# A change to a kernel

A Trainium2 kernel in raw Bass. Each change is traced through the code before it is run; then its result is given, and at the end why.

## The inputs

From the reference program:

~~~python
kernel_name = 'mk_adaln_ffn_d2_seqx_r4_cb9d26'
~~~

The reference program's inputs, by name, type and shape:

~~~text
x: float32 [4, 512, 256]
cond_8: float32 [4, 8]
L0_cond_weight: float32 [8, 256, 256]
L0_cond_mask: float32 [256, 256]
L0_cond_bias: float32 [256]
L0_ffn_router_w: float32 [8, 256]
L0_ffn_expert_weights: float32 [8, 256, 256]
L1_cond_W_base: float32 [256, 256]
L1_cond_b_base: float32 [256]
L1_cond_As: float32 [8, 16, 256]
L1_cond_Bs: float32 [8, 256, 16]
L1_ffn_gate_w: float32 [256, 8]
L1_ffn_exp_gate: float32 [8, 256, 352]
L1_ffn_exp_up: float32 [8, 256, 352]
L1_ffn_exp_down: float32 [8, 352, 256]
L1_ffn_sh_gate: float32 [2, 256, 352]
L1_ffn_sh_up: float32 [2, 256, 352]
L1_ffn_sh_down: float32 [2, 352, 256]
~~~

## The kernel

This version passes the check below. Parts that the changes do not touch are left out, as marked.

~~~python
from contextlib import ExitStack
import concourse.bass as bass
from concourse import mybir
ALU = mybir.AluOpType
ACT = mybir.ActivationFunctionType
AX = mybir.AxisListType
F32 = mybir.dt.float32
F16 = mybir.dt.float16
I32 = mybir.dt.int32
P = 128
HI, LO = 0, 1
PASSES = ((HI, HI), (LO, HI), (HI, LO))
# ... lines 13 to 22 left out
def build_program(nc, cond_row, cond_er, xT, x, wc, mask, bias0, router, w0, wbase, bias1, lora_a, lora_b,
                  gate, w1, out):
    _, KT, N = xT.shape
    D = KT * P
    B = cond_er.shape[1]
    G = wc.shape[1]
    E = gate.shape[2]
    S = N // B
    NT = N // P
    TPB = S // P
# ... lines 33 to 37 left out
    FS = [min(P, F - P * f) for f in range(FT)]
    SHARED = NEXP - E
    FLAT = NEXP * WE
    NP = NT
    PIECE = FLAT // NP
    K_TOP = 2
    TILES = (N * K_TOP + E * (P - 1)) // P
    PAD = E // 2
    LOOPS = (TILES - 5) // 2
    TWO = NT // 2
    SF = SHARED * F
    REST = SF % P
# ... lines 50 to 63 stand in the diff
        def sem(name):
            return ctx.enter_context(nc.semaphore(name))
        def flat(ap):
            return ap.rearrange("p a b -> p (a b)")
        xrow = sb("xrow", [P, NT, ROW], F16)
        hs = sb("hs", [P, 2, KT, N], F16)
        x1 = sb("x1", [P, NT, D], F32)
        w1s = sb("w1s", [P, 2, FLAT], F16)
        wls = sb("wls", [P, B, 2, KT, D], F16)
        rs = sb("rs", [P, 2, 2, KT, E], F16)
        rin = sb("rin", [P, 2, KT, E], F32)
        ycol = sb("ycol", [P, B * G], F32)
        ercol = sb("ercol", [P, B], F32)
        b_in = sb("b_in", [P, 2, KT], F32)
        b_sc = sb("b_sc", [P, 2, KT], F32)
        ident = sb("ident", [P, P], F32)
# ... lines 80 to 86 stand in the diff
        t2 = sb("t2", [P, NT, E], F32)
        lg = sb("lg", [P, NT, E], F32)
        ex = sb("ex", [P, NT, E], F32)
        oh1 = sb("oh1", [P, NT, E], F32)
        oh2 = sb("oh2", [P, NT, E], F32)
        coef = sb("coef", [P, NT, E], F32)
        sel16 = sb("sel16", [P, 2 * NT, E], F16)
        st = sb("st", [P, 9, NT], F32)
        M1, K1, M2, SUM, S2, REC, BIAS, W1, W2 = (st[:, i, :] for i in range(9))
        cnt = sb("cnt", [P, E], I32)
        scan = sb("scan", [P, 2, PAD + E], F32)
        base = sb("base", [P, E], F32)
        idx = sb("idx", [P, 2, NT], I32)
        tef = sb("tef", [1, TILES], F32)
        te = sb("te", [1, TILES], I32)
# ... lines 102 to 109 stand in the diff
        wbs = sb("wbs", [P, B, 2, KT, D], F16, first)
        mask_in = sb("mask_in", [P, KT * D], F32, first)
        wacc = sb("wacc", [P, B, KT * D], F32, first)
        first.close()
        second = ExitStack()
        piece = sb("piece", [P, 2, PIECE], F32, second)
# ... lines 116 to 122 left out
        sil = sb("sil", [P, 2, S], F32)
        prod = sb("prod", [P, 2, S], F32)
        rows = sb("rows", [P, 2, ROW], F16)
        rT = sb("rT", [P, 2, 2, KT, P], F16)
        ract = sb("ract", [P, 2, 2, F], F16)
        aT = sb("aT", [P, 2, FT, 2, P], F16)
# ... lines 129 to 135 stand in the diff
        x_in = [w1s[:, hl, FLAT - 4 * KT * PW - (n + 1) * 2 * KT * S:FLAT - 4 * KT * PW - n * 2 * KT * S].bitcast(F32)
                .rearrange("p (k w) -> p k w", k=KT) for hl in range(2) for n in range(2)]
        YW = 2 * K_TOP * TPB * D
        yg = [yg0[:]] + [w1s[:, HI, FLAT - (n + 1) * YW:FLAT - n * YW].bitcast(F32)
                         .rearrange("p (k t d) -> p k t d", k=K_TOP, t=TPB) for n in range(B - 1)]
        diag_at = FLAT - 4 * KT * PW - 4 * KT * S - 2 * 2 * G * P
        diag = w1s[:, HI, diag_at:diag_at + 2 * 2 * G * P].bitcast(F32).rearrange("p (b g m) -> p b g m", b=2, g=G)
        bank = [ctx.enter_context(nc.psum_tensor(f"bank{i}", [P, 512], F32)) for i in range(8)]
        bank16 = [b[:].bitcast(F16) for b in bank]
        names = (
            "s_y",
            "s_mask",
# ... lines 148 to 154 stand in the diff
            "s_warm",
            "s_diag",
            "s_wbp",
            "s_wacc",
# ... lines 159 to 180 left out
            "s_pclo",
# ... lines 182 to 187 left out
            "s_trhi",
            "s_trlo",
            "s_rt",
            "s_rows",
# ... lines 192 to 198 stand in the diff
            "s_ahi",
            "s_alo",
            "s_dn",
            "s_acc",
            "s_ra",
# ... lines 204 to 219 left out
        )
        sm = {n: sem(n) for n in names}
        s_wc = [sem(f"s_wc{c}") for c in range(4)]
        s_xin = [sem(f"s_xin{c}") for c in range(B)]
# ... lines 224 to 230 stand in the diff
        block = ctx.enter_context(nc.Block())
        def w_gu(hl, k, g, f):
            full = SF - REST
            o = k * 2 * SF + (g * full + f * P if f < ST - 1 else 2 * full)
            return w1s[:, hl, o:o + (P if f < ST - 1 else 2 * REST)]
# ... lines 236 to 238 left out
        def chunk(c, hl):
            return xs[:, c * TPB:(c + 1) * TPB, hl].rearrange("p t k n -> p k t n")
        def side(i):
            return (i + i // EARLY) % 2
        def h_bank(i):
            return bank[(i + 4) % 6 if i < B * KT else 4 + i % 2]
        def turned():
            return bank[6][:, 0:2 * D].rearrange("p (t k n) -> p t k n", t=2, k=KT)
        def known(i):
            return not isinstance(i, int) or 0 <= i < TILES
        def again(i):
            return not isinstance(i, int) or i >= 2
        def landed(i, par):
            return i * 8 + (16 - 8 * par)
        def run_tiles(eng, step, ahead):
            for s in range(-2, 3):
                step(s, s % 2)
            pairs = (TILES - 3 - ahead) // 2
            with eng.Fori(0, pairs) as j:
                step(j * 2 + 3, 1)
                step(j * 2 + 4, 0)
            for s in range(3 + 2 * pairs, TILES + 1):
                step(s, s % 2)
        @block.sync
        def _(sp):
            sp.dma_start(ycol[:], cond_row.partition_broadcast(P).rearrange("p a n -> p (a n)")).then_inc(sm["s_y"], 16)
            for i in range(4):
                sp.dma_start(wc_in[:, 2 * i:2 * i + 2, :], wc[:, 2 * i:2 * i + 2, :]).then_inc(s_wc[i], 16)
            sp.dma_start(mask_in[:], mask).then_inc(sm["s_mask"], 16)
            sp.dma_start(b_in[:, 0], bias0).then_inc(sm["s_small"], 16)
            sp.dma_start(b_in[:, 1], bias1).then_inc(sm["s_small"], 16)
            sp.dma_start(rin[:, 0], router).then_inc(sm["s_small"], 16)
            sp.dma_start(rin[:, 1], gate).then_inc(sm["s_small"], 16)
            sp.dma_start(ercol[:], cond_er).then_inc(sm["s_small"], 16)
            for c in range(B):
                sp.dma_start(x_in[c], xT[:, :, c * S:(c + 1) * S]).then_inc(s_xin[c], 16)
            for c in range(B):
                sp.dma_start(w0_in[c], w0[:, :, c * PW:(c + 1) * PW]).then_inc(s_w0in[c], 16)
            sp.wait_ge(sm["s_wacc"], 3)
            sp.wait_ge(sm["s_wbp"], 1)
            sp.dma_start(x1[:], x).then_inc(sm["s_xm"], 16)
            sp.wait_ge(sm["s_h"], B * KT)
# ... lines 281 to 316 stand in the diff
                sp.wait_ge(sm["s_acc"], t + 2)
                sp.wait_ge(sm["s_cmb"], t + 2)
                sp.dma_start(out[:, t:t + 2], x1[:, t:t + 2]).then_inc(sm["s_out"], 16)
            sp.wait_ge(sm["s_out"], 16 * TWO)
        @block.gpsimd
        def _(pool):
            done = [0]
            def link(ins):
                done[0] += 1
                ins.then_inc(sm["s_pool"], 1)
                pool.wait_ge(sm["s_pool"], done[0])
# ... lines 328 to 336 stand in the diff
            nc.gpsimd.memset(scan[:], 0.0)
            nc.gpsimd.memset(sel16[:], 0.0)
            link(nc.gpsimd.memset(ones16[:], 1.0))
            nc.gpsimd.affine_select(out=ident16[:], in_=ones16[:], compare_op=ALU.is_equal, fill=0.0, base=0,
                                    pattern=[[-1, P]], channel_multiplier=1)
            nc.gpsimd.affine_select(out=before[:], in_=ones16[:], compare_op=ALU.is_gt, fill=0.0, base=0,
                                    pattern=[[1, P]], channel_multiplier=-1).then_inc(sm["s_const"], 1)
# ... lines 344 to 350 left out
                pool.wait_ge(sm["s_w0sc"], j + 1)
                nc.gpsimd.tensor_tensor(w0s[:, LO, :, j * PW:(j + 1) * PW], w0_in[j],
                                        w0s[:, HI, :, j * PW:(j + 1) * PW], ALU.subtract).then_inc(sm["s_w0lo"], 1)
            for i in range(NP):
# ... lines 355 to 379 stand in the diff
                    pool.wait_ge(sm["s_acc"], (c + 1) * TPB)
                pool.wait_ge(sm["s_scaled"], t + 1)
                nc.gpsimd.tensor_tensor(x1[:, t], x1[:, t], yg[c][:, 0, q], ALU.add).then_inc(sm["s_add1"], 1)
        @block.scalar
        def _(act):
            def h_hi(layer, c):
                act.wait_ge(sm["s_bsc"], 1)
                for o in range(KT):
                    i = layer * B * KT + c * KT + o
                    act.wait_ge(sm["s_h"], i + 1)
                    nc.scalar.activation(hs[:, HI, o, c * S:(c + 1) * S], h_bank(i)[:], ACT.Identity,
# ... lines 391 to 435 left out
                nc.scalar.activation(x1[:, t], x1[:, t], ACT.Identity, bias=BIAS[:, t:t + 1]).then_inc(sm["s_bias"], 1)
            def tr_hi(m):
                act.wait_ge(sm["s_tr"], m + 1)
                nc.scalar.activation(xs[:, 2 * m:2 * m + 2, HI], turned(), ACT.Copy, scale=SX).then_inc(sm["s_trhi"], 1)
# ... lines 440 to 446 stand in the diff
                nc.scalar.activation(w1s[:, HI, i * PIECE:(i + 1) * PIECE], piece[:, i % 2], ACT.Copy,
                                     scale=SW).then_inc(sm["s_pchi"], 1)
                act.wait_ge(sm["s_pchi"], i + 1)
                nc.scalar.activation(piece[:, i % 2], piece[:, i % 2], ACT.Copy, scale=SW).then_inc(sm["s_pcsc"], 1)
            def wl_hi(b):
                act.wait_ge(sm["s_wlf"], b + 1)
                nc.scalar.activation(flat(wls[:, b, HI]), wl[:, b % 2], ACT.Copy).then_inc(sm["s_wlhi"], 1)
# ... lines 454 to 476 left out
            def shared_act(i):
                c, f, p = i // ST, i % ST, side(i)
                M = SR[f]
                gate = bank[2 * p][0:P] if f < ST - 1 else bank[2 * p][REST:2 * REST]
# ... lines 481 to 493 left out
                if f == 0 and c >= 2:
                    act.wait_ge(sm["s_dn"], (c - 1) * TPB)
                nc.scalar.activation(acts[0:M, c % 2, f, HI], prod[0:M, p], ACT.Copy).then_inc(sm["s_ahi"], 1)
            for i in range(EARLY):
                shared_act(i)
                if i == ST + 1:
                    exps(2, slice(0, NT), 1.0 / (SH1 * SW))
            def step(s, par):
                i, q = s + 1, 1 - par
                if known(i):
                    act.wait_ge(sm["s_rg"], i + 1)
                    if again(i):
                        act.wait_ge(sm["s_rprod"], i - 1)
                    nc.scalar.activation(sil[:, q, 0:F], bank[2 * q][:, 0:F], ACT.Silu,
                                         scale=1.0 / (SH1 * SW)).then_inc(sm["s_rsil"], 1)
                    act.wait_ge(sm["s_rprod"], i + 1)
                    if again(i):
                        act.wait_ge(sm["s_rc"], i - 1)
                    nc.scalar.activation(ract[:, q, HI], prod[:, q, 0:F], ACT.Copy).then_inc(sm["s_rhi"], 1)
                i = s - 1
                if known(i):
                    act.wait_ge(sm["s_rd"], i + 1)
                    if again(i):
                        act.wait_ge(s_put[q], landed(i - 2, q))
                    nc.scalar.activation(yb[:, q], bank[6 + q][:, 0:D], ACT.Copy).then_inc(sm["s_ry"], 1)
            act.wait_ge(sm["s_prod"], EARLY)
            run_tiles(act, step, 1)
            act.wait_ge(sm["s_rprod"], TILES)
            for i in range(EARLY, B * ST):
                shared_act(i)
                for c in SCALED.get(i, ()):
                    act.wait_ge(s_yg[c], 16 * K_TOP)
# ... lines 526 to 530 left out
        def _(dve):
            done = [0]
            def link(ins):
                done[0] += 1
                ins.then_inc(sm["s_dve"], 1)
                dve.wait_ge(sm["s_dve"], done[0])
            def h_lo(layer, c):
                for o in range(KT):
                    i = layer * B * KT + c * KT + o
                    dve.wait_ge(sm["s_hhi"], i + 1)
                    nc.vector.scalar_tensor_tensor(hs[:, LO, o, c * S:(c + 1) * S], h_bank(i)[:],
                                                   b_sc[:, layer, o:o + 1], hs[:, HI, o, c * S:(c + 1) * S],
                                                   ALU.add, ALU.subtract).then_inc(sm["s_hlo"], 1)
            def masked(b):
                src = bank[7][:] if b == 3 else wacc[:, b]
                nc.vector.scalar_tensor_tensor(wacc[:, b], src, SWB, mask_in[:], ALU.mult,
                                               ALU.mult).then_inc(sm["s_wacc"], 1)
# ... lines 548 to 553 left out
            for g in range(G):
                if g % 2 == 0:
                    dve.wait_ge(s_wc[g // 2], 16)
                for b in range(2):
                    y = ycol[:, b * G + g:b * G + g + 1]
                    if g == 0:
                        ins = nc.vector.tensor_scalar(wacc[:, b], wc_in[:, g], y, None, ALU.mult)
                    else:
                        dve.wait_ge(sm["s_dve"], done[0] - 1)
                        ins = nc.vector.scalar_tensor_tensor(wacc[:, b], wc_in[:, g], y, wacc[:, b], ALU.mult, ALU.add)
                    ins.then_inc(sm["s_dve"], 1)
# ... lines 565 to 571 left out
            nc.vector.tensor_scalar(b_sc[:, 1], b_in[:, 1], SH1, None, ALU.mult).then_inc(sm["s_bsc"], 1)
            wb_lo(0)
            dve.wait_ge(sm["s_rsp"], 1)
            nc.vector.scalar_tensor_tensor(rs[:, :, LO].rearrange("p a k e -> p a (k e)"),
                                           rin[:].rearrange("p a k e -> p a (k e)"), SW,
                                           rs[:, :, HI].rearrange("p a k e -> p a (k e)"),
                                           ALU.mult, ALU.subtract).then_inc(sm["s_rsp"], 1)
# ... lines 579 to 613 left out
            def shares0(half, tiles):
# ... lines 615 to 626 left out
                nc.vector.scalar_tensor_tensor(BIAS[:, tiles], S2[:, tiles], SH0 * SW, SUM[:, tiles], ALU.mult,
                                               ALU.mult).then_inc(sm["s_r0"], 1)
            def take_logits(layer, half, tiles):
                dve.wait_ge(sm["s_log"], 4 if layer else half + 1)
                at = bank[6 + layer][:, tiles.start * E:tiles.stop * E].rearrange("p (t e) -> p t e", e=E)
                ins = nc.vector.tensor_copy(lg[:, tiles], at)
                ins.then_inc(sm["s_lg"], 1)
# ... lines 634 to 636 left out
            dve.wait_ge(sm["s_const"], 1)
# ... lines 638 to 642 left out
            def tr_lo(m):
                dve.wait_ge(sm["s_trhi"], m + 1)
                nc.vector.scalar_tensor_tensor(xs[:, 2 * m:2 * m + 2, LO], turned(), SX, xs[:, 2 * m:2 * m + 2, HI],
                                               ALU.mult, ALU.subtract).then_inc(sm["s_trlo"], 1)
            def lora_scaled(b):
                if b >= 2:
                    dve.wait_ge(sm["s_lora"], b - 1)
                nc.vector.tensor_scalar(lbw[:, b % 2], lb[:], ercol[:, b:b + 1], LORA_SCALE * SWC, ALU.mult,
                                        ALU.mult).then_inc(sm["s_lbw"], 1)
            def wl_sum(b):
                dve.wait_ge(sm["s_lora"], b + 1)
                nc.vector.scalar_tensor_tensor(wl[:, b % 2], wb_in[:], SWC, bank[7][:], ALU.mult,
                                               ALU.add).then_inc(sm["s_wlf"], 1)
# ... lines 656 to 663 left out
            for m in range(TWO):
# ... lines 665 to 668 left out
                for j in range(PAIRS):
                    n = 2 * (m * PAIRS + j)
                    for h in range(2):
                        e = 2 * j + h
                        for a in range(2):
# ... lines 674 to 678 left out
                            nc.vector.scalar_tensor_tensor(x1[:, t], bank[(n + a) % 4][:, h * D:(h + 1) * D],
                                                           coef[:, t, e:e + 1], x1[:, t], ALU.mult,
                                                           ALU.add).then_inc(sm["s_comb"], 1)
# ... lines 682 to 698 left out
            def shares1():
                dve.wait_ge(sm["s_exp"], 3)
                link(nc.vector.tensor_tensor(t1[:], oh1[:], oh2[:], ALU.add))
                link(nc.vector.tensor_tensor(t1[:], ex[:], t1[:], ALU.mult))
                link(nc.vector.tensor_reduce(S2, t1[:], AX.X, ALU.add))
                link(nc.vector.reciprocal(REC, S2))
                link(nc.vector.tensor_scalar(REC, REC, 1.0 / (SA * SW), None, ALU.mult))
                link(nc.vector.tensor_tensor(coef[:], t1[:], each(REC, ALL), ALU.mult))
                link(nc.vector.tensor_tensor(t1[:], oh1[:], coef[:], ALU.mult))
                link(nc.vector.tensor_reduce(W1, t1[:], AX.X, ALU.add))
                link(nc.vector.tensor_tensor(t1[:], oh2[:], coef[:], ALU.mult))
                nc.vector.tensor_reduce(W2, t1[:], AX.X, ALU.add).then_inc(sm["s_w1"], 1)
                dve.wait_ge(sm["s_w1"], 1)
            def groups():
                dve.wait_ge(sm["s_rank"], 1)
                link(nc.vector.tensor_scalar(cnt[:], bank[6][:, NT * E:NT * E + E], float(P - 1), None, ALU.add))
                link(nc.vector.tensor_scalar(cnt[:], cnt[:], 7, None, ALU.arith_shift_right))
                link(nc.vector.tensor_copy(scan[:, 0, PAD:], cnt[:]))
                for i, d in enumerate((1, 2, 4)):
                    a, b = scan[:, i % 2], scan[:, (i + 1) % 2]
                    link(nc.vector.tensor_tensor(b[:, PAD:], a[:, PAD:], a[:, PAD - d:PAD - d + E], ALU.add))
                upto = scan[:, 1, PAD:]
                link(nc.vector.tensor_tensor(base[:], upto, cnt[:], ALU.subtract))
            def slots():
                rank = bank[6][:, 0:NT * E].rearrange("p (t e) -> p t e", t=NT)
                link(nc.vector.scalar_tensor_tensor(t2[:], per_expert(base[:]), float(P), rank, ALU.mult, ALU.add))
                link(nc.vector.tensor_tensor(t1[:], oh1[:], t2[:], ALU.mult))
# ... lines 726 to 732 stand in the diff
                link(nc.vector.tensor_reduce(tef[:], tile_no[:], AX.X, ALU.add))
                link(nc.vector.tensor_scalar(tef[:], tef[:], float(E - 1), float(WE), ALU.min, ALU.mult))
                link(nc.vector.tensor_scalar(te[:], tef[:], float(SHARED * WE), None, ALU.add))
                for n, first_tile in enumerate((2, 3, 5, 6)):
                    tiles = te[:, first_tile:first_tile + 2 * LOOPS - 1:2]
                    ins = nc.vector.tensor_copy(te4[:, :, n], tiles)
                ins.then_inc(sm["s_idx"], 1)
            def combine(t):
                c, q = t // TPB, t % TPB
                dve.wait_ge(sm["s_add1"], t + 1)
                nc.vector.scalar_tensor_tensor(x1[:, t], yg[c][:, 1, q], W2[:, t:t + 1], x1[:, t],
                                               ALU.mult, ALU.add).then_inc(sm["s_cmb"], 1)
            def shared_dve(i):
                c, f, p = i // ST, i % ST, side(i)
                M = SR[f]
                up = bank[2 * p + 1][0:M] if f < ST - 1 else bank[2 * p][0:M]
# ... lines 749 to 752 left out
                nc.vector.scalar_tensor_tensor(prod[0:M, p], up, SA / (SH1 * SW), sil[0:M, p], ALU.mult,
                                               ALU.mult).then_inc(sm["s_prod"], 1)
# ... lines 755 to 759 left out
            def accumulate(c, tiles=()):
                if c == B - 1:
                    dve.wait_ge(sm["s_cmb"], NT)
                for q in range(TPB):
                    t = c * TPB + q
                    dve.wait_ge(sm["s_dn"], t + 1)
                    nc.vector.scalar_tensor_tensor(x1[:, t], bank[4 + q][:, 0:D], 1.0 / (SA * SW), x1[:, t],
                                                   ALU.mult, ALU.add).then_inc(sm["s_acc"], 1)
# ... lines 768 to 770 left out
            for i in range(EARLY):
# ... lines 772 to 774 left out
                    largest(ALL)
                    second(ALL)
                    nc.vector.tensor_copy(sel16[:, NT:], t1[:]).then_inc(sm["s_sel"], 1)
                if i == 4:
# ... lines 779 to 785 stand in the diff
            def step(s, par):
                i, q = s - 1, 1 - par
                if known(i):
                    dve.wait_ge(sm["s_rc"], i + 1)
                    if again(i):
                        dve.wait_ge(sm["s_rd"], i - 1)
                    n = FT - 1
                    nc.vector.tensor_copy(aT[:, q, 0:n].rearrange("p f a n -> p (f a n)").bitcast(F32),
                                          bank[5][:, 0:n * P])
                    nc.vector.tensor_copy(aT[0:FS[n], q, n].rearrange("p a n -> p (a n)").bitcast(F32),
                                          bank[5][0:FS[n], n * P:FT * P]).then_inc(sm["s_rcx"], 1)
                i = s + 2
                if known(i):
                    dve.wait_ge(sm["s_ra"], i + 1)
                    if again(i):
                        dve.wait_ge(sm["s_ru"], i - 1)
                    nc.vector.tensor_copy(rT[:, par].rearrange("p a k n -> p (a k n)").bitcast(F32),
                                          bank[4][:, 0:D]).then_inc(sm["s_rx"], 1)
                i = s + 1
                if known(i):
                    dve.wait_ge(sm["s_ru"], i + 1)
                    dve.wait_ge(sm["s_rsil"], i + 1)
                    nc.vector.scalar_tensor_tensor(prod[:, q, 0:F], bank[2 * q + 1][:, 0:F], SA / (SH1 * SW),
                                                   sil[:, q, 0:F], ALU.mult, ALU.mult).then_inc(sm["s_rprod"], 1)
                    dve.wait_ge(sm["s_rhi"], i + 1)
                    nc.vector.tensor_tensor(ract[:, q, LO], prod[:, q, 0:F], ract[:, q, HI],
                                            ALU.subtract).then_inc(sm["s_rlo"], 1)
            dve.wait_ge(sm["s_ahi"], EARLY)
            run_tiles(dve, step, 2)
            shares1()
            t = 0
            for i in range(EARLY, B * ST):
                shared_dve(i)
                if i in DOWN:
                    accumulate(DOWN[i], range(TPB))
                    t = TPB
                elif TPB <= t < 2 * TPB:
# ... lines 823 to 829 left out
        def _(pe):
            def group(out_ap, terms, s=None):
                for i, (l, r) in enumerate(terms):
                    mm = nc.tensor.matmul(out_ap, l, r, start=(i == 0), stop=(i == len(terms) - 1))
                if s is not None:
                    mm.then_inc(sm[s], 1)
                return mm
            pe.wait_ge(sm["s_warm"], 1)
            for _ in range(WARM):
                nc.tensor.matmul(bank[0][:], warm[:, 0:P], warm[:], start=True, stop=True)
            for g in range(G):
                if g % 2 == 0:
                    pe.wait_ge(s_wc[g // 2], 16)
                for b in range(2):
                    if b == 1 or g < G2:
                        pe.wait_ge(sm["s_diag"], 2 * g + b + 1)
                        mm = nc.tensor.matmul(bank[6 + b][:], diag[:, b, g], wc_in[:, g], start=(g == 0),
                                              stop=(g == (G - 1 if b else G2 - 1)))
            mm.then_inc(sm["s_wbp"], 1)
# ... lines 849 to 857 left out
            def logits(layer, c):
                pe.wait_ge(sm["s_hlo"], (layer * B + c + 1) * KT)
                for t in range(c * TPB, (c + 1) * TPB):
                    mm = group(bank[6 + layer][:, t * E:(t + 1) * E],
                               [(hs[:, a, k, t * P:(t + 1) * P], rs[:, layer, b, k, :])
                                for k in range(KT) for a, b in PASSES])
                if c % 2 == 1:
                    mm.then_inc(sm["s_log"], 1)
# ... lines 866 to 874 left out
            def lora(b):
# ... lines 876 to 878 left out
                for k in range(KT):
                    mm = nc.tensor.matmul(bank[7][:, k * D:(k + 1) * D], la[:, k * P:(k + 1) * P], lbw[:, b % 2],
                                          start=True, stop=True)
                mm.then_inc(sm["s_lora"], 1)
            def transposes(m):
# ... lines 884 to 889 left out
                for a in range(2):
                    for k in range(KT):
                        o = (a * KT + k) * P
                        mm = nc.tensor.transpose(bank[6][:, o:o + P], x1[:, 2 * m + a, k * P:(k + 1) * P], ident[:])
                mm.then_inc(sm["s_tr"], 1)
            def token_rows(c, tiles):
                for t in range(c * TPB + tiles[0], c * TPB + tiles[1] + 1):
                    if t >= c * TPB + 2:
                        pe.wait_ge(sm["s_rows"], t - 1)
                    for a in range(2):
                        for k in range(KT):
                            o = (a * KT + k) * P
                            mm = nc.tensor.transpose(bank16[4 + t % 2][:, o:o + P], hs[:, a, k, t * P:(t + 1) * P],
                                                     ident16[:])
                    mm.then_inc(sm["s_rt"], 1)
            def layer1_input(c):
                pe.wait_ge(sm["s_trlo"], (c + 1) * TPB // 2)
                pe.wait_ge(sm["s_wllo"], c + 1)
                if c >= 1:
                    pe.wait_ge(sm["s_rows"], c * TPB)
                project(1, c)
            for m in range(TWO):
                for j in range(PAIRS):
# ... lines 913 to 916 left out
                    for a in range(2):
# ... lines 918 to 921 left out
                        group(bank[n % 4][:], [(hs[:, x, k, t * P:(t + 1) * P], w0s[:, y, k, j * PW:(j + 1) * PW])
# ... lines 923 to 943 left out
            def down(c, parts=(range(ST),)):
                for part in parts:
                    pe.wait_ge(sm["s_alo"], c * ST + part[-1] + 1)
                    for q in range(TPB):
# ... lines 948 to 954 stand in the diff
                            for n, (a, b) in enumerate(PASSES):
                                mm = nc.tensor.matmul(bank[4 + q][:, 0:D],
                                                      acts[0:SR[f], c % 2, f, a, q * P:(q + 1) * P], w_dn(b, f),
                                                      start=(f == 0 and n == 0), stop=(f == ST - 1 and n == 2))
                        if part[-1] == ST - 1:
                            mm.then_inc(sm["s_dn"], 1)
            def gate_up(i, between=None):
                c, f, p = i // ST, i % ST, side(i)
                if i == 0:
                    pe.wait_ge(sm["s_pclo"], -(-SHARED * WE // PIECE))
# ... lines 965 to 968 left out
                for g in range(2 if f < ST - 1 else 1):
                    if g and between is not None:
                        transposes(between)
                    mm = group(bank[2 * p + g][0:P if f < ST - 1 else 2 * REST],
                               [(w_gu(a, k, g, f), hs[:, b, k, c * S:(c + 1) * S])
                                for k in range(KT) for a, b in PASSES])
                mm.then_inc(sm["s_gu"], 1)
            def ranks():
                pe.wait_ge(sm["s_sel"], 1)
                sel = sel16[:].rearrange("p t e -> p (t e)")
                nc.tensor.matmul(bank[6][:, 0:NT * E], before[:], sel[:, NT * E:], start=True, stop=False)
                for d in range(1, NT):
                    nc.tensor.matmul(bank[6][:, 0:NT * E], ones16[:], sel[:, (NT - d) * E:(2 * NT - d) * E],
                                     start=False, stop=(d == NT - 1))
                for t in range(NT, 2 * NT):
# ... lines 984 to 996 stand in the diff
                    layer1_input(B - 1)
                if i == 2:
                    logits(1, B - 1)
                if i == 3:
                    token_rows(B - 1, (0, 1))
# ... lines 1002 to 1007 stand in the diff
                q = 1 - par
                i = s + 2
                if known(i):
                    pe.wait_ge(s_row[par], landed(i, par))
                    if isinstance(i, int) and i == 1:
                        pe.wait_ge(sm["s_rx"], i)
                    for a in range(2):
                        for k in range(KT):
                            o = (a * KT + k) * P
                            mm = nc.tensor.transpose(bank16[4][:, o:o + P], rows[:, par, o:o + P], ident16[:])
                    mm.then_inc(sm["s_ra"], 1)
                i = s - 1
                if known(i):
                    pe.wait_ge(sm["s_rcx"], i + 1)
                    if again(i):
                        pe.wait_ge(sm["s_ry"], i - 1)
                    group(bank[6 + q][:, 0:D],
                          [(aT[0:FS[f], q, f, a], w1s[0:FS[f], b, bass.ds(down_at + (KT * 2 * F + f * D), D)])
                           for f in range(FT) for a, b in PASSES], "s_rd")
                i = s
                if known(i):
                    pe.wait_ge(sm["s_rlo"], i + 1)
                    for f in range(FT):
                        for a in range(2):
                            o = (2 * f + a) * P
                            mm = nc.tensor.transpose(bank16[5][0:FS[f], o:o + P],
                                                     ract[:, par, a, f * P:f * P + FS[f]], ident16[:])
                    mm.then_inc(sm["s_rc"], 1)
                i = s + 2
                if known(i):
                    pe.wait_ge(sm["s_rx"], i + 1)
                    for g, done in enumerate(("s_rg", "s_ru")):
                        group(bank[2 * par + g][:, 0:F],
                              [(rT[:, par, a, k], w1s[:, b, bass.ds(gate_at + (k * 2 + g) * F, F)])
                               for k in range(KT) for a, b in PASSES], done)
            pe.wait_ge(sm["s_acc"], TPB + 1)
            for s in range(-2, 3):
                step(s, s % 2, places[s - 1] if s >= 1 else None, places[s + 2])
            with pe.Fori(0, LOOPS) as j:
                a, b, c, d = experts(te4[0:1, bass.ds(j, 1), :].rearrange("p a b -> p (a b)"))
                step(j * 2 + 3, 1, a, c)
                step(j * 2 + 4, 0, b, d)
            places = experts(te[0:1, TILES - 3:TILES])
            for s in range(3 + 2 * LOOPS, TILES + 1):
                step(s, s % 2, places[s - 1 - (TILES - 3)], None)
                if s == TILES - 2:
                    gate_up(EARLY)
            pe.wait_ge(sm["s_rcx"], TILES)
            for i in range(EARLY, B * ST):
                if i > EARLY:
                    if i == EARLY + 1:
                        pe.wait_ge(sm["s_rprod"], TILES)
                    gate_up(i)
                if i in DOWN:
                    pe.wait_ge(sm["s_ry"], TILES)
                    down(DOWN[i])
            down(B - 1, (range(ST - 2), range(ST - 2, ST)))
def kernel(x, cond_8, L0_cond_weight, L0_cond_mask, L0_cond_bias, L0_ffn_router_w, L0_ffn_expert_weights,
# ... lines 1066 to 1070 left out
    Bb, S, D = x.shape
    N, KT = Bb * S, D // P
    E, R, _ = L1_cond_As.shape
# ... lines 1074 to 1097 left out
    ins = {
# ... lines 1099 to 1121 left out
~~~

## The check

Each version is built for the chip and then run in the instruction-level simulator with its race detector on. The run must end, and the outputs must be finite and agree with the reference within bounds. A version can fail by a data race, a semaphore race, a deadlock, NaN or inf, wrong values, a read of memory that it has not written, or a refusal by the build. The simulator fills memory that was never written with NaN and refuses most reads of bytes that still belong to an earlier tile.

## Change 1, to the kernel above

~~~diff
--- before.py
+++ after.py
@@ -50,14 +50,16 @@
     ST = SF // P + 1
     SR = [P] * (ST - 1) + [REST]
     EARLY = 3 * ST
-    DOWN = {ST + 1: 0, EARLY - 1: 1, EARLY + 1: 2}
+    DOWN = {ST + 2: 0, EARLY - 1: 1, EARLY + 1: 2}
     WARM = 9
     SCALED = {EARLY + 1: (0, 1), EARLY + 3: (2,), B * ST - 1: (3,)}
     G2 = G - 2
-    ROW = 2 * D + 2
+    ROW = 2 * D
+    DUMMY = 2 * P
+    ENTRIES = K_TOP * NT
     w1_flat = w1.rearrange("p e w -> p (e w)")
-    slot_rows = nc.dram_tensor("slot_rows", (TILES * P, ROW), F16).ap()
-    results = nc.dram_tensor("results", (P + K_TOP * N, D), F32).ap()
+    token_store = nc.dram_tensor("token_store", (N, ROW), F16).ap()
+    results = nc.dram_tensor("results", (DUMMY + K_TOP * N, D), F32).ap()
     with ExitStack() as ctx:
         def sb(name, shape, dt, where=ctx):
             return where.enter_context(nc.sbuf_tensor(name, shape, dt))
@@ -80,7 +82,17 @@
         ident16 = sb("ident16", [P, P], F16)
         before = sb("before", [P, P], F16)
         ones16 = sb("ones16", [P, P], F16)
-        zrow = sb("zrow", [P, ROW], F16)
+        lane16 = sb("lane16", [P, P], F16)
+        tile16 = sb("tile16", [P, TILES], F16)
+        lane = sb("lane", [P, 1], F32)
+        dummy = sb("spare", [P, TILES], F32)
+        slot_hi = sb("slot_hi", [P, ENTRIES], F32)
+        slot_lo = sb("slot_lo", [P, ENTRIES], F32)
+        inv = sb("inv", [P, 2, TILES], F32)
+        row_f = sb("row_f", [P, TILES], F32)
+        aux_f = sb("aux_f", [P, TILES], F32)
+        row_in = sb("row_in", [P, TILES], I32)
+        row_out = sb("row_out", [P, TILES], I32)
         rank_e = sb("rank_e", [P, E], F32)
         tile_no = sb("tile_no", [1, TILES, E], F32)
         t1 = sb("t1", [P, NT, E], F32)
@@ -102,8 +114,7 @@
         te4 = sb("te4", [1, LOOPS, 4], I32)
         exp_warm = sb("exp_warm", [1, 1], F32)
         warm = sb("warm", [P, 512], F16)
-        xs = xrow[:, :, 0:2 * D].rearrange("p t (a k n) -> p t a k n", a=2, k=KT)
-        place = xrow[:, :, 2 * D:ROW].bitcast(I32)
+        xs = xrow[:].rearrange("p t (a k n) -> p t a k n", a=2, k=KT)
         l0 = ExitStack()
         w0s = sb("w0s", [P, 2, KT, E * D], F16, l0)
         first = ExitStack()
@@ -129,7 +140,9 @@
         yb = sb("yb", [P, 2, D], F32)
         yg0 = sb("yg0", [P, K_TOP, TPB, D], F32)
         acts = sb("acts", [P, 2, ST, 2, S], F16)
-        ids = sb("ids", [P, 2], I32)
+        hot_lo = yg0[:].rearrange("p k t d -> p (k t d)").bitcast(F16).rearrange("p (n m) -> p n m", n=ENTRIES)
+        hot_hi = wls[:].rearrange("p b a k d -> p (b a k d)")[:, 0:ENTRIES * 2 * TILES].rearrange(
+            "p (n a i) -> p n a i", n=ENTRIES, a=2)
         wc_in = x1[:].rearrange("p a b -> p (a b)").rearrange("p (g w) -> p g w", g=G)
         w0_in = [w1s[:, hl, FLAT - (n + 1) * 2 * KT * PW:FLAT - n * 2 * KT * PW].bitcast(F32)
                  .rearrange("p (k w) -> p k w", k=KT) for hl in range(2) for n in range(2)]
@@ -148,7 +161,7 @@
             "s_small",
             "s_xm",
             "s_lw",
-            "s_zero",
+            "s_tok",
             "s_const",
             "s_pool",
             "s_dve",
@@ -192,7 +205,9 @@
             "s_sel",
             "s_rank",
             "s_idx",
-            "s_scat",
+            "s_hot",
+            "s_inv",
+            "s_rowid",
             "s_gu",
             "s_sil",
             "s_prod",
@@ -224,7 +239,6 @@
         s_w0in = [sem(f"s_w0in{c}") for c in range(PAIRS)]
         s_piece = [sem(f"s_piece{c}") for c in range(NP)]
         s_row = [sem(f"s_row{c}") for c in range(2)]
-        s_ids = [sem(f"s_ids{c}") for c in range(2)]
         s_put = [sem(f"s_put{c}") for c in range(2)]
         s_yg = [sem(f"s_yg{c}") for c in range(B)]
         SMALL = 16 * 5
@@ -281,36 +295,23 @@
             sp.dma_start(la[:], lora_a).then_inc(sm["s_lw"], 16)
             sp.dma_start(lb[:], lora_b).then_inc(sm["s_lw"], 16)
             sp.dma_start(wb_in[:], wbase).then_inc(sm["s_lw"], 16)
+            def keep(c):
+                sp.wait_ge(sm["s_rows"], (c + 1) * TPB)
+                sp.dma_start(token_store[c * S:(c + 1) * S, :].rearrange("(t p) w -> p t w", p=P),
+                             xrow[:, c * TPB:(c + 1) * TPB]).then_inc(sm["s_tok"], 16)
             for i in range(NP):
                 if i >= 2:
                     sp.wait_ge(sm["s_pclo"], i - 1)
                 sp.dma_start(piece[:, i % 2], w1_flat[:, i * PIECE:(i + 1) * PIECE]).then_inc(s_piece[i], 16)
-                if i == 0:
-                    sp.wait_ge(sm["s_const"], 1)
-                if i >= 2:
-                    first, end = ((i + n - 2) * TILES // (NP - 2) for n in range(2))
-                    sp.dma_start(slot_rows[first * P:end * P, :].rearrange("(i p) w -> p i w", p=P),
-                                 zrow[:].unsqueeze(1).to_broadcast([P, end - first, ROW])).then_inc(sm["s_zero"], 16)
-            def load(i, par):
-                sp.dma_start(rows[:, par], slot_rows[bass.ds(i * P, P), :]).then_inc(s_row[par], 16)
-            def step(s, par):
-                if known(s + 4):
-                    sp.wait_ge(sm["s_ra"], s + 3)
-                    load(s + 4, par)
-                if known(s):
-                    if again(s):
-                        sp.wait_ge(s_put[par], landed(s - 2, par))
-                    sp.dma_start(ids[:, par:par + 1].bitcast(F16),
-                                 slot_rows[bass.ds(s * P, P), 2 * D:ROW]).then_inc(s_ids[par], 16)
-            sp.wait_ge(sm["s_scat"], 16 * K_TOP * NT)
-            load(0, 0)
-            load(1, 1)
-            run_tiles(sp, step, 4)
+                if i in (8, 12):
+                    keep(i // 4 - 2)
+            keep(2)
+            keep(3)
             sp.wait_ge(s_put[0], 16 * ((TILES + 1) // 2))
             sp.wait_ge(s_put[1], 16 * (TILES // 2))
             for c in range(B):
                 for k in range(K_TOP):
-                    at = P + k * N + c * S
+                    at = DUMMY + k * N + c * S
                     sp.dma_start(yg[c][:, k], results[at:at + S, :].rearrange("(t p) d -> p t d", p=P)
                                  ).then_inc(s_yg[c], 16)
             for t in range(0, NT, 2):
@@ -328,9 +329,14 @@
             link(nc.gpsimd.memset(ident[:], 0.0))
             link(nc.gpsimd.affine_select(out=ident[:], in_=ident[:], compare_op=ALU.not_equal, fill=1.0, base=0,
                                          pattern=[[-1, P]], channel_multiplier=1))
-            nc.gpsimd.memset(zrow[:, 0:2 * D], 0.0)
-            nc.gpsimd.iota(zrow[:, 2 * D:ROW].bitcast(I32), [[0, 1]], base=0, channel_multiplier=1)
-            nc.gpsimd.iota(place, [[P, NT], [0, 1]], base=P, channel_multiplier=1)
+            nc.gpsimd.iota(lane16[:], [[1, P]], base=0, channel_multiplier=0, allow_small_or_imprecise_dtypes=True)
+            nc.gpsimd.iota(tile16[:], [[1, TILES]], base=0, channel_multiplier=0,
+                           allow_small_or_imprecise_dtypes=True)
+            nc.gpsimd.iota(lane[:], [[0, 1]], base=0, channel_multiplier=1, allow_small_or_imprecise_dtypes=True)
+            nc.gpsimd.iota(dummy[:, 0:TILES - 1], [[0, TILES // 2], [P, 2]], base=0, channel_multiplier=1,
+                           allow_small_or_imprecise_dtypes=True)
+            nc.gpsimd.iota(dummy[:, TILES - 1:TILES], [[0, 1]], base=(TILES - 1) % 2 * P, channel_multiplier=1,
+                           allow_small_or_imprecise_dtypes=True)
             nc.gpsimd.iota(rank_e[:], [[-1, E]], base=E, channel_multiplier=0, allow_small_or_imprecise_dtypes=True)
             nc.gpsimd.iota(tile_no[:], [[1, TILES], [0, E]], base=0, channel_multiplier=0,
                            allow_small_or_imprecise_dtypes=True)
@@ -355,25 +361,22 @@
                 pool.wait_ge(sm["s_pcsc"], i + 1)
                 nc.gpsimd.tensor_tensor(w1s[:, LO, i * PIECE:(i + 1) * PIECE], piece[:, i % 2],
                                         w1s[:, HI, i * PIECE:(i + 1) * PIECE], ALU.subtract).then_inc(sm["s_pclo"], 1)
-            pool.wait_ge(sm["s_zero"], 16 * (NP - 2))
-            pool.wait_ge(sm["s_idx"], 1)
-            for k in range(K_TOP):
-                if k:
-                    pool.wait_ge(sm["s_scat"], 16 * NT)
-                    link(nc.gpsimd.iota(place, [[P, NT], [0, 1]], base=P + N, channel_multiplier=1))
-                for t in range(NT):
-                    if not k:
-                        pool.wait_ge(sm["s_rows"], t + 1)
-                    pool.indirect_dma_start(slot_rows, bass.IndirectOffsetOnAxis(idx[:, k, t:t + 1], 0),
-                                            xrow[:, t], None).then_inc(sm["s_scat"], 16)
-            for i in range(TILES):
-                q = i % 2
-                if i >= 1:
-                    pool.wait_ge(s_put[1 - q], landed(i - 1, 1 - q))
-                pool.wait_ge(s_ids[q], landed(i, q))
+            pool.wait_ge(sm["s_tok"], 16 * B)
+            pool.wait_ge(sm["s_rowid"], 1)
+            def fetch(i):
+                if i >= 2:
+                    pool.wait_ge(sm["s_ra"], i - 1)
+                pool.indirect_dma_start(rows[:, i % 2], None, token_store,
+                                        bass.IndirectOffsetOnAxis(row_in[:, i:i + 1], 0)).then_inc(s_row[i % 2], 16)
+            def put(i):
                 pool.wait_ge(sm["s_ry"], i + 1)
-                pool.indirect_dma_start(results, bass.IndirectOffsetOnAxis(ids[:, q:q + 1], 0),
-                                        yb[:, q], None).then_inc(s_put[q], 16)
+                pool.indirect_dma_start(results, bass.IndirectOffsetOnAxis(row_out[:, i:i + 1], 0),
+                                        yb[:, i % 2], None).then_inc(s_put[i % 2], 16)
+            for s in range(-4, TILES + 1):
+                if known(s + 4):
+                    fetch(s + 4)
+                if known(s - 1):
+                    put(s - 1)
             for t in range(NT):
                 c, q = t // TPB, t % TPB
                 if t % TPB == 0 and c != B - 1:
@@ -440,7 +443,7 @@
             def copy_rows(c, tiles=(0, TPB - 1)):
                 for t in range(c * TPB + tiles[0], c * TPB + tiles[1] + 1):
                     act.wait_ge(sm["s_rt"], t + 1)
-                    nc.scalar.activation(xrow[:, t, 0:2 * D], bank16[4 + t % 2][:, 0:2 * D],
+                    nc.scalar.activation(xrow[:, t], bank16[4 + t % 2][:, 0:2 * D],
                                          ACT.Copy).then_inc(sm["s_rows"], 1)
             def split_piece(i):
                 act.wait_ge(s_piece[i], 16)
@@ -726,7 +729,31 @@
                 link(nc.vector.tensor_reduce(W1, t1[:], AX.X, ALU.add))
                 link(nc.vector.tensor_tensor(t1[:], oh2[:], t2[:], ALU.mult))
                 link(nc.vector.tensor_reduce(W2, t1[:], AX.X, ALU.add))
-                nc.vector.tensor_copy(idx[:], st[:, 7:9]).then_inc(sm["s_idx"], 1)
+                link(nc.vector.tensor_copy(idx[:], st[:, 7:9]))
+                link(nc.vector.tensor_scalar(idx[:], idx[:], 7, None, ALU.arith_shift_right))
+                link(nc.vector.tensor_copy(slot_hi[:], idx[:].rearrange("p k t -> p (k t)")))
+                link(nc.vector.scalar_tensor_tensor(slot_lo[:], slot_hi[:], -float(P),
+                                                    st[:, 7:9].rearrange("p k t -> p (k t)"), ALU.mult, ALU.add))
+            def hot_lanes(k):
+                dve.wait_ge(sm["s_pclo"], NP)
+                for n in range(k * NT, (k + 1) * NT):
+                    nc.vector.tensor_scalar(hot_lo[:, n], lane16[:], slot_lo[:, n:n + 1], None, ALU.is_equal)
+            def hot_tiles():
+                for n in range(ENTRIES):
+                    ins = nc.vector.tensor_scalar(hot_hi[:, n, 1], tile16[:], slot_hi[:, n:n + 1], float(n + 2),
+                                                  ALU.is_equal, ALU.mult)
+                link(ins)
+                nc.vector.tensor_scalar(hot_hi[:, :, 0], hot_hi[:, :, 1], 0.0, lane[:, 0:1], ALU.is_gt,
+                                        ALU.mult).then_inc(sm["s_hot"], 1)
+            def slot_tokens():
+                dve.wait_ge(sm["s_inv"], 1)
+                link(nc.vector.tensor_copy(inv[:].rearrange("p a i -> p (a i)"), bank[6][:, 0:2 * TILES]))
+                link(nc.vector.scalar_tensor_tensor(row_f[:], inv[:, 1], float(P), inv[:, 0], ALU.mult, ALU.add))
+                link(nc.vector.scalar_tensor_tensor(aux_f[:], inv[:, 1], 0.0, dummy[:], ALU.is_equal, ALU.mult))
+                link(nc.vector.tensor_tensor(row_out[:], row_f[:], aux_f[:], ALU.add))
+                link(nc.vector.tensor_scalar(aux_f[:], inv[:, 1], NT + 1.5, -float(N), ALU.is_gt, ALU.mult))
+                link(nc.vector.scalar_tensor_tensor(row_f[:], row_f[:], -float(DUMMY), aux_f[:], ALU.add, ALU.add))
+                nc.vector.tensor_scalar(row_in[:], row_f[:], 0.0, None, ALU.max).then_inc(sm["s_rowid"], 1)
             def tile_experts():
                 link(nc.vector.tensor_tensor(tile_no[:], tile_no[:],
                                              scan[0:1, 1, PAD:].unsqueeze(1).to_broadcast([1, TILES, E]), ALU.is_ge))
@@ -779,7 +806,13 @@
                     groups()
                 if i == 5:
                     slots()
+                    hot_lanes(0)
                 if i == 6:
+                    hot_lanes(1)
+                    hot_tiles()
+                if i == 7:
+                    slot_tokens()
+                if i == 8:
                     tile_experts()
                 if i in DOWN:
                     accumulate(DOWN[i])
@@ -948,7 +981,7 @@
                         if part[0] == 0:
                             if c == 0:
                                 pe.wait_ge(sm["s_rows"], NT)
-                                pe.wait_ge(sm["s_idx"], 1)
+                                pe.wait_ge(sm["s_rowid"], 1)
                             else:
                                 pe.wait_ge(sm["s_acc"], (c - 1) * TPB + q + 1)
                         for f in part:
@@ -984,13 +1017,20 @@
                     mm = nc.tensor.matmul(bank[6][:, NT * E:NT * E + E], ones16[:], sel[:, t * E:(t + 1) * E],
                                           start=(t == NT), stop=(t == 2 * NT - 1))
                 mm.then_inc(sm["s_rank"], 1)
+            def inverse():
+                pe.wait_ge(sm["s_hot"], 1)
+                for n in range(ENTRIES):
+                    mm = nc.tensor.matmul(bank[6][:, 0:2 * TILES], hot_lo[:, n],
+                                          hot_hi[:, n].rearrange("p a i -> p (a i)"),
+                                          start=(n == 0), stop=(n == ENTRIES - 1))
+                mm.then_inc(sm["s_inv"], 1)
             def experts(ap):
                 return nc.values_load_multi_w_load_instructions(
                     ap, engines=(nc.tensor.engine,), min_val=SHARED * WE, max_val=(NEXP - 1) * WE,
                     skip_runtime_bounds_check_because="the table's entries are clamped where it is made")[1]
             for i in range(EARLY):
                 if i == EARLY - 1:
-                    pe.wait_ge(sm["s_idx"], 2)
+                    pe.wait_ge(sm["s_idx"], 1)
                     places = experts(te[0:1, 0:5])
                 gate_up(i, TWO - 1 if i == 0 else None)
                 if i == 1:
@@ -1002,6 +1042,8 @@
                 if i == 4:
                     token_rows(B - 1, (2, 3))
                     ranks()
+                if i == 7:
+                    inverse()
                 if i in DOWN:
                     down(DOWN[i])
             def step(s, par, down_at, gate_at):
~~~

### Trace

1. Hunks, in order.
- `DOWN`: `down(0)` moves from i = ST+1 to ST+2; `ROW` = 2D; `token_store` replaces `slot_rows`; `results` now has 2P dummy rows.
- New tiles `lane16` to `row_out`; `zrow`, `place` and `ids` go; `xs` is all of `xrow`.
- `hot_lo` is a view of `yg0`, `hot_hi` a view of `wls`.
- Semaphores `s_tok`, `s_hot`, `s_inv`, `s_rowid` come; `s_zero`, `s_scat`, `s_ids` go.
- SP: `keep(c)` stores `xrow`; its tile loop goes; `at` starts at `DUMMY`.
- Pool: new iotas; `fetch` gathers into `rows`; `put` scatters by `row_out`.
- ACT: `copy_rows` writes `xrow[:, t]`.
- DVE: `slots` extended; `hot_lanes`, `hot_tiles`, `slot_tokens` added.
- PE: `down(0)` waits on `s_rowid`; `inverse` writes `bank[6]` at i = 7; `s_idx` wait drops to 1.

2. Sizes. `turned()` splits 2D columns with t = 2 inside one bank, and `wl` takes KT·D columns of `bank[7]`, so D = 256, KT = 2. `bank[2*p+g][0:P]` against S columns gives S = 512, TPB = 4. B = 4 from `SCALED`, so NT = NP = 16, N = 2048, ENTRIES = 32. Three scan steps give E = 8, TILES = (4096+1016)//128 = 39. `SCALED` and the old i == 6 need EARLY > 8, so ST ≥ 3; its exact value is left out.

3. View shapes. `yg0` holds 2·4·256 fp32 = 4096 fp16 = 32 × 128, matching `hot_lo`. `wls` holds 4·2·2·256 = 4096 fp16; `hot_hi` needs 32·2·39 = 2496. `bank[6][:, 0:78]` fits. New SBUF is under 2 KiB per partition, while `zrow` (1028 bytes) goes.

4. Index arithmetic. Entry n = k·16+t, lane p, has slot = hi·128+lo. The matmul gives `inv[m,0,i]` = p and `inv[m,1,i]` = n+2, exact in fp16. `row_f` = 128(n+2)+p = 256+k·2048+t·128+p, which equals `DUMMY + k*N + token`. For n ≥ 16, n+2 ≥ 18 > 17.5, so N is subtracted: `row_in` = token. Empty slots give −256, clamped to 0, and `row_out` = p + 128·(i%2). The iota `[[0,19],[128,2]]` covers 38 columns and the last has base 0. Indices are unique in each scatter, and all in bounds.

5. Can SP's `keep` deadlock against the pieces? `keep(0)` at i = 8 waits `s_rows` ≥ 4 and holds back pieces 9 on; `keep(1)` at i = 12 waits 8. A cycle needs ACT to run `split_piece(9)` before `copy_rows(0)`, or `split_piece(13)` before `copy_rows(1)`. ACT's order (lines 454 to 476) is left out. `keep(3)` needs `s_rows` ≥ 16 after all pieces, reached by `token_rows(B-1,(2,3))` at i = 4.

6. `xrow` read by `keep` against `tr_hi`/`tr_lo` writes: `copy_rows(c)` overwrites the same tiles after PE consumed `xs`, and `keep` waits on its increments. Pool reads `token_store` after `s_tok` ≥ 64, the full count of four DMAs. Ordered.

7. Does `hot_hi` overwrite `wls` early? PE last reads `wls` in `layer1_input(B-1)` at i = 1; `ranks` at i = 4 increments `s_rank`, which `groups()` waits on before i = 6. The Trainium skill, TensorE: Matmul & The Clock Gate, states that matmuls complete in program order. DVE's own `wls` writes preceded `s_wllo`, which PE waited on. Safe through `s_rank`.

8. Does `hot_lo` overwrite live bytes? `yg0` is allocated after `first.close()`, and may reuse the bytes of a closed stack (lines 116 to 122 are left out). `dve.wait_ge(sm["s_pclo"], NP)` orders it after the last read of `piece`. PE passed a `s_pclo` wait only for shared pieces, but piece 15 depends on SP, ACT and Pool, and `keep(1)` precedes it. The later DMA into `yg[0]` follows `s_put`, hence `s_rowid`, hence `s_inv`.

9. DVE neighbours. `slot_lo` is linked before `hot_lanes`. `hot_lanes` writes carry no increment, but `link(ins)` in `hot_tiles` follows them on the in-order queue, and `s_hot` comes after. The last `hot_tiles` op reads `hot_hi[:,:,1]` and writes `[:,:,0]`, disjoint, after the link. `lane16`, `tile16`, `lane`, `dummy` precede Pool's `link(memset(ones16))` and `s_const`, on which DVE waits. `aux_f` and `row_f` rewrites are all linked.

10. `bank[6]`. `inverse` follows `s_hot`, so DVE's reads in `groups` and `slots` are done. It is one group, `start=(n == 0)`. `slot_tokens` reads after `s_inv`; the next PE write (`s_rd`) follows `s_row`, so `s_rowid`. No collision.

11. PE/DVE cycle? `inverse` at PE i = 7 needs DVE i = 6, whose `shared_dve` needs `gate_up` ≤ 6. `down(0)` waits `s_rowid` from DVE i = 7, which needs `inverse`. With ST ≥ 5, `down(0)` sits at i ≥ 7, and at i = 7 `inverse()` is written before `down`. The old code had `s_idx` ≥ 1 at DVE i = 5 and `DOWN` at ST+1, so ST ≥ 4; with ST = 4, `down(0)` at i = 6 would block before `inverse`. The shift of the producer by two against `DOWN` by one fits ST = 5 or more, but F is left out. With ST = 5: PE i = 7 runs `gate_up(7)`, `inverse`, `down(0)`; DVE i = 7 runs `slot_tokens`, then `accumulate(0)`. No cycle. `s_idx` has one increment, at i = 8, before EARLY−1 = 14.

12. Pool loop. s = −4, −3: `fetch(0)`, `fetch(1)`; s = −2: `fetch(2)` waits `s_ra` ≥ 1. s = 1: `fetch(5)` waits `s_ra` ≥ 4 (PE step 1), `put(0)` waits `s_ry` ≥ 1 (ACT step 1). PE step 2 needs row 4, fetched at s = 0. ACT step 3 needs `s_put[0]` ≥ 16, from `put(0)`, which needs PE only through step 1. s = 34 fetches 38; s = 39 puts 38. No cycle.

13. Removed waits. The wait `s_put[1-q]` between puts is gone, and SP's `s_put[par]` wait with it. Puts i−1 and i now use different dummy halves. Puts i−2 and i share dummy rows: `put(i)` waits `s_ry` ≥ i+1, and ACT wrote `yb[:, q]` after `act.wait_ge(s_put[q], landed(i - 2, q))`. The same chain keeps one DMA in flight per `s_put`. On `s_row`, `fetch(i)` follows `s_ra` ≥ i−1, which follows PE's wait on `landed(i-2)`. Final counts are 20 and 19 puts, matching SP's waits. A detector that charges an indirect scatter with all of `results` would see puts i−1 and i unordered; the Trainium skill does not say how it treats them. The old scatter loop issued 16 unwaited scatters into `slot_rows` with disjoint indices, so a whole-tensor charge would have flagged that.

14. Operand legality. `tensor_scalar` on fp16 with two scalars: one fp32 pointer plus an immediate. The shift on `idx` is int32 to int32. `tensor_tensor(row_out, ...)` writes int32 from fp32 integers below 2^24. Each op has at most one PSUM input. Matmul operands are both fp16.

15. Weighing. No printed line yields a certain fault. Open points are ACT's unseen order in step 5, ST in step 11, and byte reuse under `hot_lo`. The riskiest new access is adjacent puts into `results`, closed by the parity of `dummy` and ACT's `s_put[q]` wait. The version is forecast to pass.

Verdict before the run: it passes the check (chance of passing: 66 in 100).

### Result

The version passed the check. It also gave the right result on a Trainium2 chip.

## Why change 1 passed

A near version failed with a data race:

~~~text
RaceCondition: Single-core race (core 0)
WRITE(yg0) without proper synchronization with prior op READ(piece) which is Pool instruction #42, but this WRITE is only synchronized with Pool instructions through #41.
Prior Instruction I-217 :  PL TensorTensor wait:S[s_pcsc]>=15 out=[dt.float16@w1s_set+40800:[[43520, 128], [1, 1360]]] in=[dt.float32@piece_set:[[2720, 128], [1, 1360]], dt.float16@w1s_set+19040:[[43520, 128], [1, 1360]]] op=AluOpType.subtract  update:S[s_pclo]++1
[cut]
~~~

From that version to this one:

~~~diff
--- before.py
+++ after.py
@@ -736,4 +736,5 @@
                                                     st[:, 7:9].rearrange("p k t -> p (k t)"), ALU.mult, ALU.add))
             def hot_lanes(k):
+                dve.wait_ge(sm["s_pclo"], NP)
                 for n in range(k * NT, (k + 1) * NT):
                     nc.vector.tensor_scalar(hot_lo[:, n], lane16[:], slot_lo[:, n:n + 1], None, ALU.is_equal)
~~~

The weak place is `hot_lo`, a view of `yg0`. This change makes DVE write it at i = 5 and i = 6, where `yg0` used to be first written by the late DMA from `results`. The message shows that `yg0` shares bytes with `piece`; the lines that cause the reuse are left out.

The rule comes from the Trainium skill, Trainium Architecture — The Big Picture: engines run in parallel, and only semaphores order them. `dve.wait_ge(sm["s_pclo"], NP)` supplies that order. Pool increments `s_pclo` once per subtract, so 16 means every read of `piece` has finished. Each subtract waited on `s_pcsc`, so ACT's in-place scaling has finished too.

The near version lacks only this wait. I-217 waits `s_pcsc` ≥ 15 and reads `w1s` at 19040 = 14 × 1360, so it is piece 14, in `piece[:, 0]`. DVE was ordered only through Pool #41, the instruction before. That order likely came from SP's wait `s_pclo` ≥ 14 before loading piece 15, passed on through ACT. Without the wait, the one-hot writes could replace `piece` before Pool forms the LO weights; no chip run of that version is shown. This version passed the check and was also right on the chip.

The trace in hindsight. Step 10 is false in one point: the next PE write to `bank[6]` after `inverse` is not the `s_rd` group but `down(0)`, which writes `bank[4 + q]` at q = 2; `pe.wait_ge(sm["s_rowid"], 1)` orders it after the read in `slot_tokens`, so the step's conclusion holds. Step 8 decided it: it suspected reuse under `hot_lo` and quoted the `s_pclo` wait, though the overlap itself rested on left-out lines. Step 15 ranked the adjacent puts as riskiest and left that reuse open; the near version's race is there. Step 5 rested on ACT's unseen order. Step 11 assumed ST = 5; the message's row of 43520 gives FLAT = 21760, which likely means F = 352 and ST = 6, so `down(0)` at i = 8 still follows `inverse`. Step 13 leaned partly on the old scatter loop. The pass settles these doubts: no deadlock, and no race reported between adjacent puts.

To carry over. When a change gives a buffer an earlier first write through a new view, and the buffer was allocated after a stack was closed, check which freed tensors may lie under it. The writing engine must be ordered after their last readers on other engines, for example by a wait for their full count.
